# A change to a kernel

A Trainium2 kernel in Tile for eight cores. Each change is traced through the code before it is run; then its result is given, and at the end why.

## The inputs

From the reference program:

~~~python
kernel_name = 'mk_decoder_preln_d1_seqx_r4_c11409'
~~~

The reference program's inputs, by name, type and shape, before any split over the cores:

~~~text
x: bfloat16 [8, 256, 256]
ctx_768: bfloat16 [8, 256, 192]
L0_attn_W_qkvb: bfloat16 [256, 3088]
L0_attn_W_o: bfloat16 [1024, 256]
L0_attn_ln_g: bfloat16 [256]
L0_attn_ln_b: bfloat16 [256]
L0_xattn_Wq: bfloat16 [256, 1024]
L0_xattn_Wk: bfloat16 [192, 1024]
L0_xattn_Wv: bfloat16 [192, 1024]
L0_xattn_Wout: bfloat16 [1024, 256]
L0_xattn_bout: bfloat16 [256]
L0_ffn_router_w: bfloat16 [256, 8]
L0_ffn_w1: bfloat16 [8, 256, 1024]
L0_ffn_w2: bfloat16 [8, 1024, 256]
~~~

## The kernel

This version passes the check below.

~~~python
import numpy as np
from concourse import mybir
import concourse.bass as bass
BF = mybir.dt.bfloat16
F32 = mybir.dt.float32
U32 = mybir.dt.uint32
AF = mybir.ActivationFunctionType
OP = mybir.AluOpType
AX = mybir.AxisListType
MESH = ("core_a", "core_b", "hbm")
GROUPS = [list(range(8))]
def input_shard_spec():
    return {
        "L0_xattn_Wq": (None, MESH),
        "L0_xattn_Wk": (None, MESH),
        "L0_xattn_Wv": (None, MESH),
        "L0_ffn_w1": (MESH, None, None),
        "L0_ffn_w2": (MESH, None, None),
    }
def _consts():
    import ml_dtypes
    p = np.arange(128)
    t, b = p // 16, p % 16
    same_b = b[:, None] == b[None, :]
    strict = same_b & (t[:, None] < t[None, :])
    incl = same_b & (t[:, None] <= t[None, :])
    same_t = t[:, None] == t[None, :]
    l1 = same_t & (b[:, None] < b[None, :])
    u = t[:, None] < t[None, :]
    blk = np.zeros((128, 2))
    blk[:64, 0] = 1
    blk[64:, 1] = 1
    iota = np.broadcast_to(np.arange(1, 257), (128, 256))
    cb = np.concatenate([np.eye(128), -1.0 * strict, incl, l1, u, same_t, np.ones((128, 128)), blk, iota], axis=1)
    cf = np.concatenate([
        np.eye(128), np.ones((128, 128)),
        np.broadcast_to(np.arange(8), (128, 8)),
        1 + p[:, None] + 128 * np.arange(16)[None, :],
        np.broadcast_to(256.0 * np.arange(8) + 1, (128, 8)),
    ], axis=1)
    spread = np.zeros((8, 4, 2, 64))
    for h in range(8):
        spread[h, h // 2, h % 2] = 1
    own = np.zeros((8, 128, 256), np.float32)
    for c in range(8):
        m = np.zeros((2, 8, 8))
        m[:, :, c] = 1
        own[c, :, :128] = m.reshape(1, 128)
        m = np.zeros((2, 8, 8))
        m[:, c, :] = 1
        own[c, :, 128:] = m.reshape(1, 128)
    return (cb.astype(ml_dtypes.bfloat16), cf.astype(np.float32), own, spread.reshape(8, 512).astype(ml_dtypes.bfloat16))
def kernel(tc, ins, outs):
    nc = tc.nc
    out = outs[0]
    EPS = 1e-5
    GAP_LN = 9
    LAG = 2
    SM = 1.5 / float(np.sqrt(128.0))
    KN2 = (60.0 / (16.0 * SM)) ** 2
    cb_np, cf_np, own_np, cs_np = _consts()
    cb_d = nc.inline_tensor(cb_np)
    cf_d = nc.inline_tensor(cf_np)
    own_d = nc.inline_tensor(own_np)
    cs_d = nc.inline_tensor(cs_np)
    pid_a = nc.sync.partition_id()
    import contextlib
    with contextlib.ExitStack() as es:
        P = lambda name, bufs=1: es.enter_context(tc.sbuf_pool(name=name, bufs=bufs))
        wp = P("weights")
        st = P("state")
        tmp = P("tmp", 2)
        tmp3 = P("tmp3", 4)
        tmp1 = P("tmp1", 1)
        psS = es.enter_context(tc.psum_pool(name="psS", bufs=3))
        psO = es.enter_context(tc.psum_pool(name="psO", bufs=3))
        psM = es.enter_context(tc.psum_pool(name="psM", bufs=2))
        cur = {"p": "s"}
        def M(name, dt=F32, n=512, tag=None):
            tag = tag or cur["p"]
            pool = {"s": psS, "o": psO, "m": psM}[tag]
            return pool.tile([128, n], dt, name=name, tag=tag)
        xt = [st.tile([128, 256], BF, name=f"xt{g}") for g in range(2)]
        def load_x(g):
            src = ins["x"][:, 128 * g:128 * g + 128, :].rearrange("t (b r) d -> t b r d", r=8)
            nc.sync.dma_start(out=xt[g][:], in_=src[:, :, bass.ds(pid_a, 1), :].rearrange("t b o d -> t (b o) d"))
        load_x(0)
        idt = wp.tile([128, 128], BF, name="idt")
        nc.scalar.dma_start(out=idt[:], in_=cb_d[:, 0:128])
        wqkv = [wp.tile([128, 2, 1544], BF, name=f"wqkv{hf}") for hf in range(2)]
        wsrc = ins["L0_attn_W_qkvb"].rearrange("(k p) n -> p k n", p=128)
        for hf in range(2):
            for k in range(2):
                nc.sync.dma_start(out=wqkv[hf][:, k, :], in_=wsrc[:, k, 1544 * hf:1544 * hf + 1544])
        load_x(1)
        cb = wp.tile([128, 1026], BF, name="cb")
        nc.sync.dma_start(out=cb[:], in_=cb_d[:, 128:1154])
        ctx = wp.tile([128, 16, 192], BF, name="ctx")
        nc.sync.dma_start(out=ctx[:], in_=ins["ctx_768"].rearrange("b s c -> (b s) c").rearrange("(p j) c -> p j c", j=16))
        cf = wp.tile([128, 288], F32, name="cf")
        nc.sync.dma_start(out=cf[:], in_=cf_d[:, :])
        spread = wp.tile([8, 512], BF, name="spread")
        nc.sync.dma_start(out=spread[:], in_=cs_d[:, :])
        vecs = wp.tile([128, 3, 256], BF, name="vecs")
        for i, nme in enumerate(("L0_attn_ln_g", "L0_attn_ln_b", "L0_xattn_bout")):
            nc.sync.dma_start(out=vecs[:, i], in_=ins[nme].rearrange("(o n) -> o n", o=1).to_broadcast([128, 256]))
        wkv = wp.tile([96, 2, 2, 128], BF, name="wkv")
        for i, nme in enumerate(("L0_xattn_Wk", "L0_xattn_Wv")):
            nc.sync.dma_start(out=wkv[:, :, i], in_=ins[nme].rearrange("(k p) n -> p k n", p=96))
        wo = wp.tile([128, 8, 256], BF, name="wo")
        nc.sync.dma_start(out=wo[:], in_=ins["L0_attn_W_o"].rearrange("(k p) n -> p k n", p=128))
        wq = wp.tile([128, 2, 128], BF, name="wq")
        nc.sync.dma_start(out=wq[:], in_=ins["L0_xattn_Wq"].rearrange("(k p) n -> p k n", p=128))
        wout = wp.tile([128, 8, 256], BF, name="wout")
        nc.sync.dma_start(out=wout[:], in_=ins["L0_xattn_Wout"].rearrange("(k p) n -> p k n", p=128))
        rw = wp.tile([128, 2, 8], BF, name="rw")
        nc.sync.dma_start(out=rw[:], in_=ins["L0_ffn_router_w"].rearrange("(k p) n -> p k n", p=128))
        w1 = wp.tile([128, 2, 1024], BF, name="w1")
        nc.sync.dma_start(out=w1[:], in_=ins["L0_ffn_w1"][0].rearrange("(k p) n -> p k n", p=128))
        w2 = wp.tile([128, 8, 256], BF, name="w2")
        nc.sync.dma_start(out=w2[:], in_=ins["L0_ffn_w2"][0].rearrange("(k p) n -> p k n", p=128))
        own = wp.tile([128, 256], F32, name="own")
        nc.sync.dma_start(out=own[:], in_=own_d[bass.ds(pid_a, 1)].rearrange("o p n -> (o p) n"))
        rwc = wp.tile([128, 2, 8], F32, name="rwc")
        ident = idt[:]
        maskT = cb[:, 0:256]
        L1m, Um, STm = cb[:, 256:384], cb[:, 384:512], cb[:, 512:640]
        ones_b = cb[:, 640:768]
        blk2 = cb[:, 768:770]
        iota = cb[:, 770:1026]
        identf = cf[:, 0:128]
        ones_f = cf[:, 128:256]
        iota8 = cf[:, 256:264]
        slotid = cf[:, 264:280]
        mh = wp.tile([128, 1], F32, name="mh")
        nc.gpsimd.memset(mh[:], -0.5)
        mhalf = mh[:]
        def center_router():
            pc = M("prw", tag="o")
            for k in range(2):
                nc.tensor.matmul(pc[:, 0:8], lhsT=ones_b, rhs=rw[:, k, :], start=(k == 0), stop=(k == 1))
            mn = wp.tile([128, 8], F32, name="rwmean")
            nc.vector.tensor_scalar(mn[:], pc[:, 0:8], 1.0 / 256, None, OP.mult)
            nc.vector.tensor_tensor(rwc[:], rw[:], mn[:].unsqueeze(1).to_broadcast([128, 2, 8]), OP.subtract)
        def rstd_of(src, nm):
            s6 = tmp.tile([128, 6], F32, name=f"s6{nm}", tag=f"s6{nm[-1]}")
            nc.vector.bn_stats(s6[:], src)
            mv = tmp.tile([128, 2], F32, name=f"mv{nm}", tag=f"mv{nm[-1]}")
            nc.vector.bn_aggr(mv[:], s6[:])
            ve = tmp.tile([128, 1], F32, name=f"ve{nm}", tag=f"ve{nm[-1]}")
            nc.vector.tensor_scalar(ve[:], mv[:, 1:2], EPS, None, OP.add)
            rs = tmp.tile([128, 1], F32, name=f"rs{nm}", tag=f"rs{nm[-1]}")
            nc.gpsimd.tensor_tensor(rs[:], ve[:], mhalf, OP.pow)
            return mv[:, 0:1], rs[:]
        h32 = [st.tile([128, 256], F32, name=f"h32{g}") for g in range(2)]
        hT = [st.tile([128, 2, 128], BF, name=f"hT{g}") for g in range(2)]
        phi = [[st.tile([128, 8, 128], BF, name=f"phi{g}{hf}") for hf in range(2)] for g in range(2)]
        Y = [[st.tile([128, 512], BF, name=f"Y{g}{hf}") for hf in range(2)] for g in range(2)]
        AT = [st.tile([128, 16, 256], BF, name=f"AT{g}", tag=f"AT{g}") for g in range(2)]
        gam = [[st.tile([128, 8], F32, name=f"gam{g}{hf}") for hf in range(2)] for g in range(2)]
        rmB = [[st.tile([128, 512], BF, name=f"rmB{g}{hf}") for hf in range(2)] for g in range(2)]
        x1 = [st.tile([128, 256], F32, name=f"x1{g}") for g in range(2)]
        x1nT = [st.tile([128, 2, 128], BF, name=f"x1nT{g}") for g in range(2)]
        xall = [st.tile([128, 8, 2, 128], BF, name=f"xall{g}") for g in range(2)]
        w4 = [wqkv[hf][:].rearrange("p k (h c) -> p k h c", c=193) for hf in range(2)]
        wqk = [wp.tile([128, 2, 2, 512], BF, name=f"wqk{hf}") for hf in range(2)]
        def run(gen):
            for _ in gen:
                pass
        def wqk_copy(hf):
            for k in range(2):
                for kq, off in ((0, 64), (1, 0)):
                    eng = nc.vector.tensor_copy if kq == 0 else nc.scalar.copy
                    eng(wqk[hf][:, k, kq, :].rearrange("p (h c) -> p h c", c=64), w4[hf][:, k, :, off:off + 64])
        def transpose_to(dst, src_bf, nm):
            pt = M(f"pt{nm}", BF, 1024)
            for k in range(2):
                nc.tensor.transpose(pt[:, 128 * k:128 * k + 128], src_bf[:, 128 * k:128 * k + 128], ident)
            return nc.vector.tensor_copy(dst[:].rearrange("p k n -> p (k n)"), pt[:, :256])
        def fw_ln(g):
            mu, rs = rstd_of(xt[g][:], f"a{g}")
            hb = tmp1.tile([128, 256], BF, name=f"hb{g}", tag=f"hb{g}")
            nc.vector.tensor_scalar(hb[:], xt[g][:], mu, rs, OP.subtract, OP.mult)
            nc.vector.tensor_scalar(h32[g][:], xt[g][:], mu, rs, OP.subtract, OP.mult)
            return transpose_to(hT[g], hb, f"h{g}")
        def fw_front(g, hf):
            for kq in range(2):
                pk = M(f"pk{g}{hf}{kq}")
                for jj in range(4):
                    for k in range(2):
                        nc.tensor.matmul(pk[:, 128 * jj:128 * jj + 128], lhsT=wqk[hf][:, k, kq, 128 * jj:128 * jj + 128], rhs=hT[g][:, k, :], start=(k == 0), stop=(k == 1))
                r1 = tmp.tile([128, 512], F32, name=f"r1{g}{hf}{kq}", tag=f"r1{g}")
                e1 = tmp.tile([128, 512], F32, name=f"e1{g}{hf}{kq}", tag=f"e1{g}")
                nc.scalar.activation(r1[:], pk[:], AF.Relu, scale=-1.0)
                nc.scalar.activation(e1[:], r1[:], AF.Exp, scale=-1.0)
                nc.vector.scalar_tensor_tensor(phi[g][hf][:, 4 * kq:4 * kq + 4, :].rearrange("p b n -> p (b n)"), pk[:], 0.0, e1[:], OP.max, OP.add)
                yield
            sm = M(f"sm{g}{hf}")
            for k in range(2):
                nc.tensor.matmul(sm[:, 0:8], lhsT=hT[g][:, k, :], rhs=w4[hf][:, k, :, 192], start=(k == 0), stop=(k == 1))
            for j in range(8):
                nc.tensor.matmul(sm[:, 8 + 2 * j:10 + 2 * j], lhsT=phi[g][hf][:, j, :], rhs=blk2, start=True, stop=True)
            nk = tmp.tile([128, 16], F32, name=f"nk{g}{hf}", tag=f"nk{g}")
            nc.vector.tensor_copy(nk[:], sm[:, 8:24])
            be = tmp.tile([128, 8], F32, name=f"be{g}{hf}", tag=f"be{g}")
            nc.scalar.activation(be[:], sm[:, 0:8], AF.Tanh, scale=0.5)
            rr = tmp.tile([128, 16], F32, name=f"rr{g}{hf}", tag=f"rr{g}")
            nc.vector.reciprocal(rr[:], nk[:])
            nc.vector.tensor_scalar(be[:], be[:], 0.5, 0.5, OP.mult, OP.add)
            nc.vector.tensor_tensor(be[:], be[:], rr[:, 0:8], OP.mult)
            nc.vector.tensor_tensor(gam[g][hf][:], be[:], rr[:, 0:8], OP.mult)
            pv = M(f"pv{g}{hf}")
            for k in range(2):
                nc.tensor.matmul(pv[:], lhsT=hT[g][:, k, :], rhs=w4[hf][:, k, :, 128:192], start=(k == 0), stop=(k == 1))
            nc.vector.tensor_tensor(Y[g][hf][:].rearrange("p (h d) -> p h d", d=64), pv[:].rearrange("p (h d) -> p h d", d=64),
                                    nk[:, 0:8].unsqueeze(2).to_broadcast([128, 8, 64]), OP.mult)
            rrs[g, hf] = rr
        rrs = {}
        def fw_gram(g, hf):
            for jj in range(2):
                yield
                pg = [M(f"pg{g}{hf}{jj}{r}", tag=("sm"[r] if g else None)) for r in range(2)]
                for q in range(2):
                    j = 2 * jj + q
                    for r in range(2):
                        ph = phi[g][hf][64 * r:64 * r + 64]
                        nc.tensor.matmul(pg[r][:, 256 * q:256 * q + 256].rearrange("p (a n) -> p a n", a=2), lhsT=ph[:, j, :],
                                         rhs=ph.rearrange("p (a j) n -> p a j n", a=2)[:, :, j, :], start=True, stop=True)
                for r in range(2):
                    for q in range(2):
                        hh = 2 * (2 * jj + q) + r
                        h = 8 * hf + hh
                        if r == 1:
                            raw = tmp.tile([128, 256], BF, name=f"raw{g}{h}", tag=f"raw{g}")
                            nc.scalar.activation(raw[:], pg[r][:, 256 * q:256 * q + 256], AF.Copy, scale=gam[g][hf][:, hh:hh + 1])
                            (nc.vector if g else nc.gpsimd).tensor_tensor(AT[g][:, h, :], raw[:], maskT, OP.mult)
                        else:
                            nc.vector.scalar_tensor_tensor(AT[g][:, h, :], pg[r][:, 256 * q:256 * q + 256], gam[g][hf][:, hh:hh + 1], maskT, OP.mult, OP.mult)
        def fw_scale(g, hf, rr):
            run(fw_scale2(g, hf, rr))
        def fw_scale2(g, hf, rr):
            pr = M(f"pr{g}{hf}")
            nc.tensor.transpose(pr[:8, 0:128], rr[:, 8:16], identf)
            rT = tmp1.tile([8, 128], BF, name=f"rT{g}{hf}", tag=f"rT{g}")
            nc.vector.tensor_scalar(rT[:], pr[:8, 0:128], 0.125, None, OP.mult)
            yield
            yield
            pb = M(f"pb{g}{hf}")
            for j in range(4):
                nc.tensor.matmul(pb[:, 128 * j:128 * j + 128], lhsT=spread[:, 128 * j:128 * j + 128], rhs=rT[:], start=True, stop=True)
            nc.scalar.copy(rmB[g][hf][:], pb[:])
        def fw_iter(g, f, it, nch):
            w = 1024 // nch
            fn = [tmp.tile([128, w], BF, name=f"f{g}{it}{c}", tag=f"f{g}{c}") for c in range(nch)]
            pfs = []
            for c in range(nch):
                pf = M(f"pf{g}{it}{c}", )
                pfs.append(pf)
                yv = Y[g][c * w // 512][:, (c * w) % 512:(c * w) % 512 + w]
                onact = c % 2
                if onact:
                    nc.tensor.matmul(pf[:, :w], lhsT=ident, rhs=yv, start=True, stop=True, skip_group_check=True)
                for hh in range(w // 64):
                    h = c * (w // 64) + hh
                    mm = nc.tensor.matmul(pf[:, 64 * hh:64 * hh + 64], lhsT=AT[g][:, h, 0:128], rhs=f[c][:, 64 * hh:64 * hh + 64],
                                     start=not onact, stop=True, skip_group_check=True)
                if onact:
                    nc.scalar.copy(fn[c][:], pf[:, :w])
                else:
                    nc.vector.tensor_tensor(fn[c][:], yv, pf[:, :w], OP.add)
            return fn, mm
        def fw_back(g, f, nch):
            w = 1024 // nch
            oT = tmp1.tile([128, 8, 128], BF, name=f"oT{g}", tag=f"oT{g}")
            for c in range(2):
                yield
                po = M(f"po{g}{c}")
                for jj in range(4):
                    for r in range(2):
                        h = 2 * (4 * c + jj) + r
                        o0 = 64 * h % w
                        nc.tensor.matmul(po[64 * r:64 * r + 64, 128 * jj:128 * jj + 128], lhsT=f[64 * h // w][:, o0:o0 + 64], rhs=AT[g][:, h, 128:256], start=True, stop=True, skip_group_check=True)
                nc.vector.tensor_tensor(oT[:, 4 * c:4 * c + 4].rearrange("p a b -> p (a b)"), po[:], rmB[g][c][:], OP.mult)
            for _ in range(2):
                yield
            pa = M(f"pa{g}")
            for j in range(8):
                nc.tensor.matmul(pa[:, :256], lhsT=oT[:, j, :], rhs=wo[:, j, :], start=(j == 0), stop=(j == 7))
            y = tmp1.tile([128, 256], F32, name=f"y{g}", tag=f"y{g}")
            nc.vector.tensor_tensor(y[:], h32[g][:], pa[:, :256], OP.add)
            mu, rs = rstd_of(y[:], f"b{g}")
            u = tmp1.tile([128, 256], F32, name=f"u{g}", tag=f"u{g}")
            nc.vector.scalar_tensor_tensor(u[:], y[:], mu, vecs[:, 0], OP.subtract, OP.mult)
            xb = tmp1.tile([128, 256], F32, name=f"xb{g}", tag=f"xb{g}")
            nc.gpsimd.tensor_tensor(xb[:], xt[g][:], vecs[:, 1], OP.add)
            nc.vector.scalar_tensor_tensor(x1[g][:], u[:], rs, xb[:], OP.mult, OP.add)
            mu, rs = rstd_of(x1[g][:], f"c{g}")
            xn = tmp1.tile([128, 256], BF, name=f"xn{g}", tag=f"xn{g}")
            nc.vector.tensor_scalar(xn[:], x1[g][:], mu, rs, OP.subtract, OP.mult)
            for _ in range(GAP_LN):
                yield
            transpose_to(x1nT[g], xn, f"x{g}")
            with tc.collective(replica_groups=GROUPS, shared_outs=[xall[g][:]], sems=1) as cc:
                n = cc.remote_dma_broadcast_einops(xall[g][:], x1nT[g][:], remote_sem=cc.sems[0], repeat="R p k n -> S p R k n")
                cc.wait_inc(cc.sems[0], n, acquire=[xall[g][:]])
        ctxT = [st.tile([128, 2048], BF, name=f"ctxT{k}", tag=f"ctxT{k}") for k in range(2)]
        KT = st.tile([128, 2048], BF, name="KT")
        V = st.tile([128, 16, 129], BF, name="V")
        nc.gpsimd.memset(V[:, :, 128:129], 1.0)
        def ctx_t():
            for jj in range(4):
                for k in range(2):
                    pt = M(f"pc{jj}{k}", BF, 1024, tag="o")
                    for q in range(4):
                        nc.tensor.transpose(pt[:96, 128 * q:128 * q + 128], ctx[:, 4 * jj + q, 96 * k:96 * k + 96], ident)
                    nc.scalar.copy(ctxT[k][:96, 512 * jj:512 * jj + 512], pt[:96, :512])
                yield
        def kproj():
            for c in range(4):
                pk = M(f"pkk{c}", tag="o")
                for k in range(2):
                    nc.tensor.matmul(pk[:], lhsT=wkv[:, k, 0], rhs=ctxT[k][:96, 512 * c:512 * c + 512], start=(k == 0), stop=(k == 1))
                nc.scalar.copy(KT[:, 512 * c:512 * c + 512], pk[:])
                yield
        def vproj():
            for c in range(4):
                pk = M(f"pvv{c}", tag="o")
                for q in range(4):
                    j = 4 * c + q
                    for k in range(2):
                        nc.tensor.matmul(pk[:, 128 * q:128 * q + 128], lhsT=ctxT[k][:96, 128 * j:128 * j + 128], rhs=wkv[:, k, 1], start=(k == 0), stop=(k == 1))
                nc.scalar.copy(V[:, 4 * c:4 * c + 4, 0:128], pk[:].rearrange("p (a b) -> p a b", a=4))
                yield
        sno = [st.tile([128, 16], BF, name=f"sno{g}") for g in range(2)]
        reo = [st.tile([128, 8, 16], BF, name=f"reo{g}") for g in range(2)]
        for g in range(2):
            nc.gpsimd.memset(sno[g][:], 0.0)
        okf = st.tile([128, 2], F32, name="okf")
        def guard():
            pm = M("pgm", tag="m")
            for k in range(2):
                nc.tensor.matmul(pm[:, :128], lhsT=wq[:, k, :], rhs=wq[:, k, :], start=(k == 0), stop=(k == 1))
            gm = tmp1.tile([128, 128], BF, name="gm", tag="gm")
            nc.scalar.copy(gm[:], pm[:, :128])
            kks = []
            for c in range(4):
                pk = M(f"pgk{c}", tag="m")
                nc.tensor.matmul(pk[:], lhsT=gm[:], rhs=KT[:, 512 * c:512 * c + 512], start=True, stop=True)
                kk = tmp3.tile([128, 512], BF, name=f"kk{c}", tag="pr")
                nc.scalar.copy(kk[:], pk[:])
                nc.gpsimd.tensor_tensor(kk[:], kk[:], KT[:, 512 * c:512 * c + 512], OP.mult)
                kks.append(kk)
            yield
            pn = M("pgn", tag="m")
            for c in range(4):
                for q in range(4):
                    nc.tensor.matmul(pn[:, 4 * c + q:4 * c + q + 1], lhsT=kks[c][:, 128 * q:128 * q + 128], rhs=ones_b[:, 0:1], start=True, stop=True, skip_group_check=True)
            km = tmp1.tile([128, 1], F32, name="km", tag="km")
            nc.vector.reduce_max(km[:], pn[:, 0:16], axis=AX.X)
            fl = tmp1.tile([128, 1], BF, name="fl", tag="fl")
            nc.vector.tensor_scalar(fl[:], km[:], KN2, None, OP.is_ge)
            yield
            pz = M("pgz", tag="m")
            nc.tensor.matmul(pz[:, 0:1], lhsT=ones_b, rhs=fl[:], start=True, stop=True)
            nc.vector.tensor_scalar(okf[:, 0:1], pz[:, 0:1], 0.5, None, OP.is_lt)
            for g in range(2):
                nc.vector.tensor_scalar(sno[g][:, 8:9], pz[:, 0:1], 0.5, None, OP.is_ge)
        aT = [st.tile([128, 8, 128], BF, name=f"aT{g}") for g in range(2)]
        aR = [st.tile([128, 8, 128], BF, name=f"aR{g}") for g in range(2)]
        zero = wp.tile([128, 512], BF, name="zero")
        nc.gpsimd.memset(zero[:], 0.0)
        def qproj(g):
            qT = tmp1.tile([128, 2, 512], BF, name=f"qT{g}", tag=f"qT{g}")
            for c in range(2):
                pq = M(f"pq{g}{c}")
                for k in range(2):
                    nc.tensor.matmul(pq[:].rearrange("p (r n) -> p r n", r=4), lhsT=wq[:, k, :], rhs=xall[g][:, 4 * c:4 * c + 4, k, :], start=(k == 0), stop=(k == 1))
                nc.scalar.activation(qT[:, c], pq[:], AF.Copy, scale=okf[:, 0:1])
            return qT
        def attn(g, qT):
            po = [M(f"po{g}{b}", tag="o") for b in range(3)]
            for b in range(3):
                nc.tensor.matmul(po[b][:, 0:387], lhsT=zero[:, 0:128], rhs=zero[:, 0:387], start=True, stop=True, skip_group_check=True)
            prs = {}
            def scores(n):
                j, c = n // 2, n % 2
                pS = M(f"pS{g}{j}{c}", tag="s")
                nc.tensor.matmul(pS[:], lhsT=KT[:, 128 * j:128 * j + 128], rhs=qT[:, c, :], start=True, stop=True)
                prs[n] = tmp3.tile([128, 512], BF, name=f"pr{g}{j}{c}", tag="pr")
                nc.scalar.activation(prs[n][:], pS[:], AF.Exp, scale=SM)
            for n in range(LAG):
                scores(n)
            for n in range(32):
                if n + LAG < 32:
                    scores(n + LAG)
                j, c = n // 2, n % 2
                for rr in range(4):
                    r = 4 * c + rr
                    nc.tensor.matmul(po[r // 3][:, 129 * (r % 3):129 * (r % 3) + 129], lhsT=prs[n][:, 128 * rr:128 * rr + 128], rhs=V[:, j, :], start=False, stop=True, skip_group_check=True)
                yield
            rl = tmp.tile([128, 8], F32, name=f"rl{g}", tag=f"rl{g}")
            for b in range(3):
                nr = 3 if b < 2 else 2
                pv = po[b][:, 0:129 * nr].rearrange("p (r n) -> p r n", n=129)
                nc.vector.reciprocal(rl[:, 3 * b:3 * b + nr], pv[:, :, 128])
                nc.vector.tensor_tensor(aT[g][:, 3 * b:3 * b + nr, :], pv[:, :, 0:128], rl[:, 3 * b:3 * b + nr].unsqueeze(2).to_broadcast([128, nr, 128]), OP.mult)
            exchange(g)
        def exchange(g):
            with tc.collective(replica_groups=GROUPS, shared_outs=[aR[g][:]], sems=1) as cc:
                n = cc.remote_dma_broadcast_einops(aR[g][:], aT[g][:], remote_sem=cc.sems[0], rearrange="R p S n -> S p R n")
                cc.wait_inc(cc.sems[0], n, acquire=[aR[g][:]])
        def attn_max(g):
            cur["p"] = "s"
            qT = tmp1.tile([128, 2, 512], BF, name=f"qT{g}", tag=f"qT{g}")
            for c in range(2):
                pq = M(f"fq{g}{c}")
                for k in range(2):
                    nc.tensor.matmul(pq[:].rearrange("p (r n) -> p r n", r=4), lhsT=wq[:, k, :], rhs=xall[g][:, 4 * c:4 * c + 4, k, :], start=(k == 0), stop=(k == 1))
                nc.vector.tensor_copy(qT[:, c], pq[:])
            for r in range(8):
                q = qT[:, r // 4, 128 * (r % 4):128 * (r % 4) + 128]
                m4 = tmp.tile([128, 4], F32, name=f"m4{g}{r}", tag="m4")
                for c in range(4):
                    pS = M(f"fS{g}{r}{c}")
                    nc.tensor.matmul(pS[:], lhsT=q, rhs=KT[:, 512 * c:512 * c + 512], start=True, stop=True)
                    nc.vector.reduce_max(m4[:, c:c + 1], pS[:], axis=AX.X)
                nb = tmp.tile([128, 1], F32, name=f"nb{g}{r}", tag="nb")
                nc.vector.reduce_max(nb[:], m4[:], axis=AX.X)
                nc.vector.tensor_scalar(nb[:], nb[:], -SM, None, OP.mult)
                po = M(f"fo{g}{r}", tag="o")
                for c in range(4):
                    pS = M(f"fT{g}{r}{c}")
                    nc.tensor.matmul(pS[:], lhsT=q, rhs=KT[:, 512 * c:512 * c + 512], start=True, stop=True)
                    pr = tmp3.tile([128, 512], BF, name=f"fp{g}{r}{c}", tag="pr")
                    nc.scalar.activation(pr[:], pS[:], AF.Exp, bias=nb[:], scale=SM)
                    pt = M(f"ft{g}{r}{c}", BF, 1024, tag="m")
                    for b in range(4):
                        nc.tensor.transpose(pt[:, 128 * b:128 * b + 128], pr[:, 128 * b:128 * b + 128], ident)
                    pT = tmp3.tile([128, 512], BF, name=f"fU{g}{r}{c}", tag="pr")
                    nc.vector.tensor_copy(pT[:], pt[:, 0:512])
                    for b in range(4):
                        nc.tensor.matmul(po[:, 0:129], lhsT=pT[:, 128 * b:128 * b + 128], rhs=V[:, 4 * c + b, :], start=(c + b == 0), stop=(c + b == 6))
                rl = tmp.tile([128, 1], F32, name=f"fl{g}{r}", tag="frl")
                nc.vector.reciprocal(rl[:], po[:, 128:129])
                nc.vector.tensor_scalar(aT[g][:, r, :], po[:, 0:128], rl[:], None, OP.mult)
            exchange(g)
        x2 = [st.tile([128, 256], F32, name=f"x2{g}") for g in range(2)]
        gate = [st.tile([128, 1], F32, name=f"gate{g}") for g in range(2)]
        snx = [st.tile([128, 256], BF, name=f"snx{g}") for g in range(2)]
        rex = {}
        fi = [st.tile([128, 1], F32, name=f"fi{g}") for g in range(2)]
        def post(g):
            rex[g] = st.tile([128, 8, 256], BF, name=f"rex{g}", tag=f"rex{g}")
            xb = tmp1.tile([128, 256], F32, name=f"xc{g}", tag=f"xb{g}")
            nc.gpsimd.tensor_tensor(xb[:], x1[g][:], vecs[:, 2], OP.add)
            aX = tmp1.tile([128, 8, 128], BF, name=f"aX{g}", tag=f"oT{g}")
            for hf in range(2):
                paT = M(f"paT{g}{hf}", BF, 1024)
                for h in range(4):
                    nc.tensor.transpose(paT[:, 128 * h:128 * h + 128], aR[g][:, 4 * hf + h, :], ident)
                (nc.scalar.copy if hf else nc.vector.tensor_copy)(aX[:, 4 * hf:4 * hf + 4].rearrange("p a b -> p (a b)"), paT[:, 0:512])
            yield
            yield
            px = M(f"px{g}")
            for h in range(8):
                nc.tensor.matmul(px[:, :256], lhsT=aX[:, h, :], rhs=wout[:, h, :], start=(h == 0), stop=(h == 7))
            nc.vector.tensor_tensor(x2[g][:], xb[:], px[:, :256], OP.add)
            yield
            yield
            pt = M(f"ptf{g}")
            xT = tmp1.tile([128, 256], F32, name=f"xT{g}", tag=f"xT{g}")
            for k in range(2):
                nc.tensor.transpose(pt[:, 128 * k:128 * k + 128], x2[g][:, 128 * k:128 * k + 128], identf)
            nc.scalar.copy(xT[:], pt[:, :256])
            yield
            pL = M(f"pL{g}")
            for k in range(2):
                nc.tensor.matmul(pL[:, 0:8], lhsT=xT[:, 128 * k:128 * k + 128], rhs=rwc[:, k, :], start=(k == 0), stop=(k == 1))
            mu, rs = rstd_of(x2[g][:], f"d{g}")
            m8 = tmp.tile([128, 8], F32, name=f"m8{g}", tag=f"m8{g}")
            nc.vector.max(m8[:], pL[:, 0:8])
            i8 = tmp.tile([128, 8], U32, name=f"i8{g}", tag=f"i8{g}")
            nc.vector.max_index(i8[:], m8[:], pL[:, 0:8])
            nc.vector.tensor_copy(fi[g][:], i8[:, 0:1])
            nc.vector.tensor_scalar(sno[g][:, 0:8], iota8, fi[g][:], None, OP.is_equal)
            nc.vector.tensor_scalar(snx[g][:], x2[g][:], mu, rs, OP.subtract, OP.mult)
            with tc.collective(replica_groups=GROUPS, shared_outs=[reo[g][:], rex[g][:]], sems=2) as cc:
                n0 = cc.remote_dma_broadcast_einops(reo[g][:], sno[g][:], remote_sem=cc.sems[0], repeat="R p n -> S p R n")
                n1 = cc.remote_dma_broadcast_einops(rex[g][:], snx[g][:], remote_sem=cc.sems[1], repeat="R p n -> S p R n")
                cc.wait_inc(cc.sems[0], n0, acquire=[reo[g][:]])
                cc.wait_inc(cc.sems[1], n1, acquire=[rex[g][:]])
            nm = tmp.tile([128, 1], F32, name=f"nm{g}", tag=f"nm{g}")
            nc.vector.tensor_scalar(nm[:], m8[:, 0:1], -1.0, rs, OP.mult, OP.mult)
            ex = tmp.tile([128, 8], F32, name=f"ex{g}", tag=f"ex{g}")
            se = tmp.tile([128, 1], F32, name=f"se{g}", tag=f"se{g}")
            nc.scalar.activation(ex[:], pL[:, 0:8], AF.Exp, bias=nm[:], scale=rs, accum_out=se[:])
            nc.vector.reciprocal(gate[g][:], se[:])
            if g == 1:
                gd = tmp.tile([128, 8], F32, name="gd", tag=f"gd{g}")
                nc.scalar.activation(gd[:], ex[:], AF.Gelu_apprx_tanh)
        def moe(load_flag):
            OH = [reo[g][:, :, 0:8] for g in range(2)]
            tot = [tmp1.tile([128, 8], BF, name=f"tot{g}", tag=f"tot{g}") for g in range(2)]
            t1 = tmp1.tile([128, 128], F32, name="t1", tag="t1")
            oo = tmp1.tile([128, 128], F32, name="oo", tag="oo")
            pp = M("pp")
            pg = [pp[:, 64 * g:64 * g + 64].rearrange("p (r e) -> p r e", e=8) for g in range(2)]
            pa = pp[:, 0:128].rearrange("p (i e) -> p i e", e=8)
            v3 = lambda tl, g: tl[:, 64 * g:64 * g + 64].rearrange("p (r e) -> p r e", e=8)
            kw = dict(stop=True, skip_group_check=True)
            for g in range(2):
                with nc.allow_low_precision("small integer counts are exact in bf16"):
                    nc.vector.reduce_sum(tot[g][:], OH[g].rearrange("p r e -> p e r"), axis=AX.X)
                if g == 0:
                    nc.tensor.matmul(pa, lhsT=Um, rhs=tot[0][:].unsqueeze(1).to_broadcast([128, 16, 8]), start=True, **kw)
                    nc.tensor.matmul(pg[1], lhsT=STm, rhs=tot[0][:].unsqueeze(1).to_broadcast([128, 8, 8]), start=False, **kw)
                for r in range(7):
                    nc.tensor.matmul(pg[g][:, r + 1:, :], lhsT=ident, rhs=OH[g][:, r:r + 1, :].to_broadcast([128, 7 - r, 8]), start=False, **kw)
                nc.tensor.matmul(pg[g], lhsT=L1m, rhs=tot[g][:].unsqueeze(1).to_broadcast([128, 8, 8]), start=False, **kw)
                if g == 1:
                    nc.tensor.matmul(pa, lhsT=Um, rhs=tot[1][:].unsqueeze(1).to_broadcast([128, 16, 8]), start=False, **kw)
                nc.vector.tensor_tensor(v3(t1, g), OH[g], v3(own, g), OP.mult)
                nc.gpsimd.tensor_tensor(v3(oo, g), OH[g], v3(own[:, 128:256], g), OP.mult)
            pos = tmp1.tile([128, 128], F32, name="pos", tag="pos")
            nc.scalar.copy(pos[:], pp[:, 0:128])
            t2 = tmp1.tile([128, 128], F32, name="t2", tag="t2")
            nc.vector.scalar_tensor_tensor(t2[:], pp[:, 0:128], 1.0, t1[:], OP.add, OP.mult)
            pe = tmp1.tile([128, 16], F32, name="pe", tag="pe")
            nc.vector.reduce_sum(pe[:], t2[:].rearrange("p (i e) -> p i e", e=8), axis=AX.X)
            npe = tmp1.tile([128, 16], F32, name="npe", tag="npe")
            nc.gpsimd.tensor_scalar(npe[:], pe[:], -1.0, None, OP.mult)
            sel = st.tile([128, 16, 256], BF, name="sel", tag="AT0")
            onact = (5, 9, 13)
            for i in range(16):
                if i in onact:
                    ab = tmp.tile([128, 256], BF, name=f"ab{i}", tag="ab")
                    nc.scalar.activation(ab[:], iota, AF.Abs, bias=npe[:, i:i + 1])
                    nc.scalar.activation(sel[:, i, :], ab[:], AF.Relu, scale=-1.0, bias=1.0)
                else:
                    lastsel = nc.vector.tensor_scalar(sel[:, i, :], iota, pe[:, i:i + 1], None, OP.is_equal)
            pX = [M(f"pX{k}", tag="o") for k in range(2)]
            for i in range(16):
                for k in range(2):
                    nc.tensor.matmul(pX[k][:, :256], lhsT=rex[i // 8][:, i % 8, 128 * k:128 * k + 128], rhs=sel[:, i, :], start=(i == 0), stop=(i == 15))
            xin = tmp1.tile([128, 2, 256], BF, name="xin", tag="xin")
            nc.vector.tensor_copy(xin[:, 0], pX[0][:, :256])
            nc.scalar.copy(xin[:, 1], pX[1][:, :256])
            bad = None
            if load_flag:
                fs = tmp1.tile([128, 1], F32, name="fs", tag="fs")
                nc.vector.reduce_sum(fs[:], reo[1][:, :, 8], axis=AX.X)
                fsi = tmp1.tile([128, 1], mybir.dt.int32, name="fsi", tag="fsi")
                nc.vector.tensor_copy(fsi[:], fs[:])
                bad = nc.values_load(fsi[0:1, 0:1], min_val=0, max_val=8)
            nc.gpsimd.tensor_tensor(oo[:], pos[:], oo[:], OP.mult)
            gi = tmp1.tile([128, 2], F32, name="gi", tag="gi")
            with tc.issue_after(lastsel.ins):
                nc.vector.tensor_reduce(gi[:], oo[:].rearrange("p (g j) -> p g j", g=2), axis=AX.X, op=OP.add)
            gb = tmp1.tile([128, 2], F32, name="gb", tag="gb")
            nc.vector.tensor_scalar(gb[:], gi[:], 256.0, 8192.0, OP.is_ge, OP.mult)
            nc.vector.tensor_tensor(gi[:], gi[:], gb[:], OP.add)
            dg = tmp1.tile([128, 2, 128], F32, name="dg", tag="dg")
            for g in range(2):
                nc.vector.tensor_scalar(gb[:, g:g + 1], fi[g][:], 256.0, 1.0, OP.mult, OP.add)
                nc.vector.tensor_tensor(gi[:, g:g + 1], gi[:, g:g + 1], gb[:, g:g + 1], OP.add)
                nc.vector.tensor_scalar(dg[:, g], identf, gi[:, g:g + 1], None, OP.mult)
            pG = M("pG", tag="m")
            nc.tensor.matmul(pG[:, :256], lhsT=ones_f, rhs=dg[:].rearrange("p g n -> p (g n)"), start=True, stop=True)
            gidx = tmp1.tile([128, 256], mybir.dt.float16, name="gidx", tag="gidx")
            nc.vector.tensor_copy(gidx[:], pG[:, :256])
            selT = st.tile([128, 16, 256], BF, name="selT", tag="AT1")
            for i in list(range(0, 16, 2)) + list(range(1, 16, 2)):
                nc.vector.tensor_scalar(selT[:, i, :], gidx[:], slotid[:, i:i + 1], None, OP.is_equal)
            yall = [st.tile([128, 8, 256], BF, name=f"yall{sb}", tag=f"ctxT{sb}") for sb in range(2)]
            hid = [tmp1.tile([128, 8, 128], BF, name=f"hid{sb}", tag=f"hid{sb}") for sb in range(2)]
            ysb = [tmp1.tile([128, 256], BF, name=f"ysb{sb}", tag=f"ysb{sb}") for sb in range(2)]
            for sb in range(2):
                for fb in range(2):
                    pH = M(f"pH{sb}{fb}")
                    for q in range(4):
                        f0 = 128 * (4 * fb + q)
                        for k in range(2):
                            nc.tensor.matmul(pH[:, 128 * q:128 * q + 128], lhsT=w1[:, k, f0:f0 + 128], rhs=xin[:, k, 128 * sb:128 * sb + 128], start=(k == 0), stop=(k == 1))
                    nc.scalar.activation(hid[sb][:, 4 * fb:4 * fb + 4, :].rearrange("p a b -> p (a b)"), pH[:], AF.Gelu_apprx_tanh)
            for sb in range(2):
                pY = M(f"pY{sb}", tag="m")
                for f in range(8):
                    nc.tensor.matmul(pY[:, :256], lhsT=hid[sb][:, f, :], rhs=w2[:, f, :], start=(f == 0), stop=(f == 7))
                nc.scalar.copy(ysb[sb][:], pY[:, :256])
            with tc.collective(replica_groups=GROUPS, shared_outs=[yall[0][:], yall[1][:]], sems=2) as cc:
                ns = [cc.remote_dma_broadcast_einops(yall[sb][:], ysb[sb][:], remote_sem=cc.sems[sb], repeat="R p n -> S p R n") for sb in range(2)]
                for sb in range(2):
                    cc.wait_inc(cc.sems[sb], ns[sb], acquire=[yall[sb][:]])
            fin = [tmp1.tile([128, 256], BF, name=f"fin{g}", tag=f"fin{g}") for g in range(2)]
            fall = [st.tile([128, 8, 256], BF, name=f"fall{g}", tag=f"rex{g}") for g in range(2)]
            pF = [M(f"pF{g}") for g in range(2)]
            for sb in range(2):
                for g in range(2):
                    for i in range(8):
                        nc.tensor.matmul(pF[g][:, :256], lhsT=selT[:, 2 * i + sb, 128 * g:128 * g + 128], rhs=yall[sb][:, i, :], start=(sb == 0 and i == 0), stop=(sb == 1 and i == 7))
                    if sb:
                        nc.vector.scalar_tensor_tensor(fin[g][:], pF[g][:, :256], gate[g][:], x2[g][:], OP.mult, OP.add)
            with tc.collective(replica_groups=GROUPS, shared_outs=[fall[0][:], fall[1][:]], sems=2) as cc:
                ns = [cc.remote_dma_broadcast_einops(fall[g][:], fin[g][:], remote_sem=cc.sems[g], repeat="R p n -> S p R n") for g in range(2)]
                for g in range(2):
                    cc.wait_inc(cc.sems[g], ns[g], acquire=[fall[g][:]])
            for g in range(2):
                dst = out[:, 128 * g:128 * g + 128, :].rearrange("t (b r) d -> t b (r d)", r=8)
                (nc.sync if g else nc.scalar).dma_start(out=dst, in_=fall[g][:].rearrange("p r d -> p (r d)"))
            return bad
        def zip_run(a, b, ta, tb, start=0):
            for n, _ in enumerate(a):
                if n >= start:
                    cur["p"] = tb
                    next(b, None)
                cur["p"] = ta
            cur["p"] = tb
            run(b)
            cur["p"] = ta
        def h1_rest():
            f = Y[1]
            sc = [fw_scale2(1, hf, rrs[1, hf]) for hf in range(2)]
            for it in range(7):
                for f in fw_iter2(1, f, it):
                    if it > 0:
                        next(sc[it // 4], None)
                    yield
            for _ in fw_back(1, f, 2):
                yield
        def fw_iter2(g, f, it):
            fn = []
            for c in range(2):
                t = tmp.tile([128, 512], BF, name=f"f{g}{it}{c}", tag=f"f{g}{c}")
                pf = M(f"pf{g}{it}{c}")
                for hh in range(8):
                    nc.tensor.matmul(pf[:, 64 * hh:64 * hh + 64], lhsT=AT[g][:, 8 * c + hh, 0:128], rhs=f[c][:, 64 * hh:64 * hh + 64], start=True, stop=True, skip_group_check=True)
                nc.vector.tensor_tensor(t[:], Y[g][c][:], pf[:], OP.add)
                fn.append(t)
                yield fn if c else f
        with tc.manual_schedule(engines={mybir.EngineType.PE}):
            def use(tag, gen, n=1):
                old, cur["p"] = cur["p"], tag
                for _ in range(n):
                    next(gen, None)
                cur["p"] = old
            cur["p"] = "s"
            c0 = fw_ln(0)
            with tc.issue_after(c0.ins):
                for hf in range(2):
                    wqk_copy(hf)
            fr = [[fw_front(g, hf) for hf in range(2)] for g in range(2)]
            ct, kp, vp, gd = ctx_t(), kproj(), vproj(), guard()
            use("s", fr[0][0], 2)
            use("s", fr[0][1], 2)
            use("o", ct, 2)
            run(fr[0][0])
            run(ct)
            run(fr[0][1])
            gr = [[fw_gram(g, hf) for hf in range(2)] for g in range(2)]
            next(gr[0][0])
            for hf in range(2):
                for _ in range(2):
                    use("s", gr[0][hf])
                    next(kp, None)
                use("s", gr[0][hf])
            with tc.issue_after(c0.ins):
                use("m", iter([0]))
                cur["p"] = "m"
                fw_ln(1)
            run(kp)
            next(gd)
            cur["p"] = "s"
            f = [Y[0][c // 2][:, 256 * (c % 2):256 * (c % 2) + 256] for c in range(4)]
            sc = [fw_scale2(0, hf, rrs[0, hf]) for hf in range(2)]
            for it in range(7):
                f, mm = fw_iter(0, f, it, 4)
                if 1 <= it <= 6:
                    use("m", sc[(it - 1) // 3])
            bk = fw_back(0, f, 4)
            use("s", bk, 5)
            next(gd)
            center_router()
            use("m", fr[1][0], 2)
            next(vp)
            next(vp)
            next(gd, None)
            use("m", fr[1][1], 2)
            run(vp)
            run(bk)
            use("m", fr[1][0])
            use("o", fr[1][1])
            cur["p"] = "m"
            for hf in range(2):
                run(gr[1][hf])
            cur["p"] = "s"
            q0 = qproj(0)
            zip_run(attn(0, q0), h1_rest(), "s", "m")
            q1 = qproj(1)
            zip_run(attn(1, q1), post(0), "s", "m", 8)
        cur["p"] = "s"
        run(post(1))
        bad = moe(True)
        with tc.If(bad > 0):
            for g in range(2):
                attn_max(g)
            for g in range(2):
                run(post(g))
            moe(False)
~~~

## The check

Each version is built for the chip and then run in the instruction-level simulator with its race detector on. The run must end, and the outputs must be finite and agree with the reference within bounds. A version can fail by a data race, a semaphore race, a deadlock, NaN or inf, wrong values, a read of memory that it has not written, or a refusal by the build. The simulator fills memory that was never written with NaN and refuses most reads of bytes that still belong to an earlier tile. Tile gives a tile its slot at its first write; tiles of one tag take their slots in the order in which the code first writes them, while other ready work may be reordered; a deadlock over slots is found when the kernel is built.

## Change 1, to the kernel above

~~~diff
--- before.py
+++ after.py
@@ -230,7 +230,7 @@
                     for q in range(2):
                         hh = 2 * (2 * jj + q) + r
                         h = 8 * hf + hh
-                        if r == 1:
+                        if r == 1 and hf + jj + q < 3:
                             raw = tmp.tile([128, 256], BF, name=f"raw{g}{h}", tag=f"raw{g}")
                             nc.scalar.activation(raw[:], pg[r][:, 256 * q:256 * q + 256], AF.Copy, scale=gam[g][hf][:, hh:hh + 1])
                             (nc.vector if g else nc.gpsimd).tensor_tensor(AT[g][:, h, :], raw[:], maskT, OP.mult)
@@ -254,7 +254,7 @@
             fn = [tmp.tile([128, w], BF, name=f"f{g}{it}{c}", tag=f"f{g}{c}") for c in range(nch)]
             pfs = []
             for c in range(nch):
-                pf = M(f"pf{g}{it}{c}", )
+                pf = M(f"pf{g}{it}{c}", tag="so"[c % 2])
                 pfs.append(pf)
                 yv = Y[g][c * w // 512][:, (c * w) % 512:(c * w) % 512 + w]
                 onact = c % 2
@@ -344,6 +344,7 @@
             nc.scalar.copy(gm[:], pm[:, :128])
             kks = []
             for c in range(4):
+                yield
                 pk = M(f"pgk{c}", tag="m")
                 nc.tensor.matmul(pk[:], lhsT=gm[:], rhs=KT[:, 512 * c:512 * c + 512], start=True, stop=True)
                 kk = tmp3.tile([128, 512], BF, name=f"kk{c}", tag="pr")
@@ -619,6 +620,8 @@
             cur["p"] = ta
         def h1_rest():
             f = Y[1]
+            for _ in gr[1][1]:
+                pass
             sc = [fw_scale2(1, hf, rrs[1, hf]) for hf in range(2)]
             for it in range(7):
                 for f in fw_iter2(1, f, it):
@@ -650,31 +653,35 @@
                     wqk_copy(hf)
             fr = [[fw_front(g, hf) for hf in range(2)] for g in range(2)]
             ct, kp, vp, gd = ctx_t(), kproj(), vproj(), guard()
+            gr = [[fw_gram(g, hf) for hf in range(2)] for g in range(2)]
             use("s", fr[0][0], 2)
             use("s", fr[0][1], 2)
+            use("o", fr[0][0])
+            use("s", gr[0][0], 2)
+            use("o", ct)
+            use("o", fr[0][1])
+            use("s", gr[0][0])
+            use("o", ct)
+            next(gr[0][1])
+            use("s", gr[0][1])
             use("o", ct, 2)
-            run(fr[0][0])
-            run(ct)
-            run(fr[0][1])
-            gr = [[fw_gram(g, hf) for hf in range(2)] for g in range(2)]
-            next(gr[0][0])
-            for hf in range(2):
-                for _ in range(2):
-                    use("s", gr[0][hf])
-                    next(kp, None)
-                use("s", gr[0][hf])
+            use("s", gr[0][1])
+            next(kp)
+            next(kp)
             with tc.issue_after(c0.ins):
-                use("m", iter([0]))
                 cur["p"] = "m"
                 fw_ln(1)
             run(kp)
-            next(gd)
             cur["p"] = "s"
             f = [Y[0][c // 2][:, 256 * (c % 2):256 * (c % 2) + 256] for c in range(4)]
             sc = [fw_scale2(0, hf, rrs[0, hf]) for hf in range(2)]
             for it in range(7):
                 f, mm = fw_iter(0, f, it, 4)
-                if 1 <= it <= 6:
+                if it == 0:
+                    next(gd)
+                if it <= 3:
+                    next(gd)
+                if it >= 1:
                     use("m", sc[(it - 1) // 3])
             bk = fw_back(0, f, 4)
             use("s", bk, 5)
@@ -684,14 +691,12 @@
             next(vp)
             next(vp)
             next(gd, None)
+            run(bk)
             use("m", fr[1][1], 2)
             run(vp)
-            run(bk)
             use("m", fr[1][0])
+            use("m", gr[1][0], 3)
             use("o", fr[1][1])
-            cur["p"] = "m"
-            for hf in range(2):
-                run(gr[1][hf])
             cur["p"] = "s"
             q0 = qproj(0)
             zip_run(attn(0, q0), h1_rest(), "s", "m")
~~~

### Trace

1. The hunks, in the diff's order.
 - `fw_gram`: the last odd head of the second half (hf=1, jj=1, q=1, r=1) goes to the VectorE branch instead of ACT plus `raw`. It touches `pg[1]`, `AT[g]`, and tag `raw{g}`.
 - `fw_iter`: `pf` takes tag `"so"[c % 2]`, so psS and psO are both used.
 - `guard`: one extra `yield` per c, before each `pgk`. It touches psM, `kk` and tag `pr`.
 - `h1_rest`: drains `gr[1][1]` before anything else. It touches psS, psM and `AT[1]`.
 - Opening schedule: `gr` is created earlier. The second parts of `fr[0][*]` go to tag `o`, and gram, `ct` and `kp` are interleaved. A no-op `use("m", iter([0]))` goes, and `next(gd)` moves.
 - Iteration loop: two `next(gd)` at it=0, one each at it=1..3. `it >= 1` replaces `1 <= it <= 6`.
 - Tail: `run(bk)` moves before `fr[1][1]`. `gr[1][0]` runs by `use("m", ..., 3)`, and the loop running both `gr[1]` halves is removed.

2. `fw_gram` branch. For hf=1, jj=1 the sum is 2 at q=0 and 3 at q=1. So columns 0:256 of `pg[1]` are read by ACT and columns 256:512 by VectorE, in one bank. Can the two reads collide? The Trainium skill's PSUM page says that two engines on one bank and quadrant raise `PSUM_COLLISION`, reads against reads included. Both reads are of one tile, and Tile's bank tracker serializes any same-bank pair of two engines within a tensor. The same kind of pair stands in `fw_front`, where VectorE copies `sm[:, 8:24]` and ACT reads `sm[:, 0:8]`. The tracker is what closes this, at a small cost in time.
 Value: the direct branch computes pg·gam·maskT, the same product without the bf16 rounding of `raw`. Its operands are one PSUM tensor, a [128,1] SBUF scalar and the SBUF mask. That is within the one-PSUM-tensor limit for VectorE, and the output is bf16 in SBUF. Legal.

3. `fw_iter` tags. c=0,1,2,3 give s,o,s,o. For odd c the identity matmul has start=True and the heads follow with start=False, in a bank of their own. Does splitting the pools break an accumulation? Each `pf` is still one tile and one bank, so no other group's start clears it. Slots: psS has 3 and psO has 3, with two taken per iteration from each. `pf` c=1 of it=2 is the fifth psO tile of the loop and waits for c=3 of it=0 or earlier to be read by `nc.scalar.copy(fn[c][:], ...)`. That copy waits only for earlier PE work and for `f0{c}` slots (two buffers). The slot for it=2 is that of it=0, last read by the it=1 matmuls, which are earlier on PE. No cycle. Earlier psO users are `kp` tiles, released by ACT copies of finished matmuls.

4. `guard` counts. Yields: one before each of c=0..3, one after the loop, one after `fl`: six.
 - it=0: call 1 makes `gm` and stops before c=0; call 2 does c=0.
 - it=1: call 3 does c=1. it=2: call 4 does c=2. it=3: call 5 does c=3 and stops at the yield after the loop.
 - The standing `next(gd)` after `use("s", bk, 5)` is call 6: `pgn`, `km`, `fl`.
 - `next(gd, None)` is call 7: `pgz`, `okf`, `sno[g][:, 8:9]`.
 So `okf` is written before `qproj(0)`, its first reader. The `kks` list is full when `pgn` reads `kks[3]`. `KT` is complete because `run(kp)` precedes the loop.

5. Slots of `guard`. Tag `pr` has 4 buffers and holds kk0..kk3 until `pgn`. Does anything else take `pr` between? Scores of `attn` come first at the zip, after call 6, and `attn_max` is later still. psM has 2 slots: `pgm`, `pgk` and the `pr`/`pb` tiles of `sc` share them. Each is read by ACT or VectorE without waiting for a later matmul. PE order at it=1 is pf c=0..3, pgk1, then pr00; all waits point backward. `sc[0]` is called at it=1,2,3 and `sc[1]` at it=4,5,6. Each needs three calls (transpose, nothing, `pb`), so both `rmB[0]` halves are written before `bk` reads them.

6. Opening schedule. `fw_front` yields twice. `use("s", fr[0][0], 2)` does both kq, and `use("o", fr[0][0])` runs the rest, writing `gam[0][0]`, `Y[0][0]` and `rrs[0,0]`. Then `use("s", gr[0][0], 2)`: call 1 stops at the leading yield, call 2 does jj=0. It reads `phi[0][0]` (both kq written) and `gam[0][0]` (written). The third call, after `fr[0][1]`, does jj=1.
 `next(gr[0][1])` only reaches the leading yield and allocates no tile. The two later `use("s", gr[0][1])` calls do jj=0 and jj=1, after `gam[0][1]` exists. All 16 heads of `AT[0]` are then written.

7. `ct` and `kp` counts. `ct` is called 1+1+2=4 times. It has four bodies each followed by a yield, so all 2048 columns of both `ctxT` are written. `kp` gets two `next` and then `run`: four bodies, all after `ct`. Neither bare `next(kp)` can raise StopIteration. psO during this stretch holds `sm`, `pv`, `pc` and `pkk` tiles. `sm` is read by `nk` and `be`; `pv` by the Y multiply, which needs `nk`. `sm` is on PE before `pv`, so these release without later PE work.

8. `fw_ln(1)`. Removing `use("m", iter([0]))` changes nothing: that iterator emits no instruction. `cur["p"]` is set to "m" inside, then to "s" before the loop. `hT[1]` is written before `fr[1]` starts.

9. `run(bk)` moved. `use("s", bk, 5)` stopped at the first of the GAP_LN yields with `xn` emitted. `run(bk)` with cur "s" then emits the transpose of `xn` and the xall[0] broadcast. Does any moved reader come too early? `xall[0]` is first read in `qproj(0)`, later. `x1nT[0]` is written just before the send. Collective order stays xall0, then the later ones, on every core. Bracketing PE work `fr[1][1]` needs only `hT[1]` and the weights.

10. Tail gram. `use("m", fr[1][0])` finishes `gam[1][0]`, then three calls of `gr[1][0]` cover the leading yield, jj=0 and jj=1, ending on StopIteration caught by `next(gen, None)`. `AT[1]` heads 0..7 are written. `use("o", fr[1][1])` writes `gam[1][1]` and `rrs[1,1]`.

11. `gr[1][1]` inside `h1_rest`. `gr` is a variable of `kernel`, assigned before the generator first runs, so the closure finds it. The first `next(b)` comes after attn's first yield. By then pS0, pS1 and pS2 hold the three psS slots. Could `pg[0]` (tag s) wait for ever? Its slot frees on exp of pS0, then pS1 for jj=1. Those exps write `pr` slots, freed by `pgn`, already earlier on PE. scores(3) comes next and takes pS2's slot, freed by exp 2, and prs[3] is the fourth `pr` buffer. `pg[1]` uses psM. `pf10` in psM then waits for the evacuations of jj=0, which need only `gam`, `maskT` and `raw1`. psO is fully held by attn's three `po`, and neither the gram nor `fw_iter2` asks for tag o.

12. Row tiles. r=0 and r=1 matmuls use different 64-row halves and write `pg[0]` and `pg[1]`, separate tiles and banks, so two row tiles never meet in a bank inside a gram step. A psS or psM slot passes on only after its readers finish, hence after its matmuls.

13. First readers of `AT[1]`. `fw_iter2` c=1 reads heads 8..15, written by the drain in the same call; `rrs[1, hf]` is read after it. The yield count of `h1_rest` is unchanged, so `bk`'s equivalent for g=1 still emits xall[1] before `qproj(1)`; `run(b)` in `zip_run` guarantees it.

14. Weighing. No unmet wait, unwritten read or illegal operand was found. The riskiest new access is the ACT/VectorE pair on `pg[1]`, closed by Tile's same-bank ordering. Next is `pg` taking psS slots between scores, closed by the exps that depend only on earlier PE work. The forecast is a pass.

Verdict before the run: it passes the check (chance of passing: 90 in 100).

### Result

The version passed the check.

## Why change 1 passed

A near version read memory that it had not written, or went out of bounds:

~~~text
concourse.bass_interp.WorkerFailure: Worker process crashed during simulation: 1 (exit code 1), 2 (exit code 1), 3 (exit code 1), 4 (exit code 1), 5 (exit code 1), 6 (exit code 1), 7 (exit code 1), 8 (exit code 1)
Worker 1 raised RuntimeError: Attempt to read data for sbuf tensor rmB01_187 (id: 45) accessed memory that's uninitialized
(The other workers' errors are in this exception's `raised`, and on stderr.)
~~~

From that version to this one:

~~~diff
--- before.py
+++ after.py
@@ -682,9 +682,8 @@
                 if it <= 3:
                     next(gd)
-                if it >= 2:
-                    use("m", sc[(it - 2) // 3])
+                if it >= 1:
+                    use("m", sc[(it - 1) // 3])
             bk = fw_back(0, f, 4)
             use("s", bk, 5)
-            use("m", sc[1])
             next(gd)
             center_router()
~~~

The easiest place to break was the call count of the scale generators. `fw_scale2` has two yields, so `rmB[g][hf]` is written only on its third call.

In this version `if it >= 1:` with `sc[(it - 1) // 3]` calls `sc[0]` at it=1,2,3 and `sc[1]` at it=4,5,6. Both halves are therefore written before `use("s", bk, 5)`.

In `fw_back`, call 2 multiplies by `rmB[g][0]` and call 3 by `rmB[g][1]`.

The near version began at it=2. `sc[0]` got it=2,3,4, and `sc[1]` only it=5,6: the transpose, then an empty step. Its third call, `use("m", sc[1])`, stood after `use("s", bk, 5)`. So `bk` read `rmB[0][1]` before any write was issued, and the message names `rmB01` as uninitialized.

The deciding rule comes from the code and the message: a read issued ahead of its only write has nothing to wait for, and the simulator refuses most such reads, this VectorE multiply's among them. The other moved work keeps writers first: `gam`, `phi` and `ctxT` precede their readers, and the guard's six yields still give `okf` before `qproj(0)`.

The trace in hindsight. The forecast was right. Step 5 decided it: `sc[1]` at "it=4,5,6", three calls needed, both halves written before `bk`; the near version's message confirms that count.

Step 13 is false in "written by the drain in the same call": `fw_iter2` yields after c=0, so the drain and c=0 fall in the first `next(b)`, and heads 8..15 are read in the second. The order still holds. Step 11's "`pf10`" should be `pf100`, since the name is `f"pf{g}{it}{c}"`.

The pass settles, for the simulator, the slot doubts of steps 3, 5 and 11 and the shared-bank read of step 2. Step 2 rests on Tile's same-bank tracking; behaviour on a chip is not run.

To carry over. When generator calls are shifted between loop trips, count the calls up to the body that writes the buffer, and check that this call stands before the call of the other generator that first reads it.
